# A change to a kernel

A Trainium2 kernel in raw Bass for eight cores. Each change is traced through the code before it is run; then its result is given, and at the end why.

## The inputs

From the reference program:

~~~python
kernel_name = 'mk_sandwich_d1_jaxref_1024_9a4362'
~~~

The reference program's inputs, by name, type and shape, before any split over the cores:

~~~text
L0_attn_x: float32 [8, 4096, 1024]
L0_attn_W_qkv: float32 [1024, 3072]
L0_attn_W_o: float32 [1024, 1024]
L0_ffn_w1: float32 [4096, 1024]
L0_ffn_b1: float32 [4096]
L0_ffn_w2: float32 [1024, 4096]
L0_ffn_b2: float32 [1024]
L0_ffn_gamma: float32 [1024]
L0_ffn_beta: float32 [1024]
~~~

## The kernel

This version passes the check below. Parts that the changes do not touch are left out, as marked.

~~~python
import numpy as np
import contextlib
import itertools
import concourse.bass as bass
import concourse.mybir as mybir
from concourse.bass_utils import run_bass_kernel_spmd
F32 = mybir.dt.float32
BF16 = mybir.dt.bfloat16
F16 = mybir.dt.float16
FP8 = mybir.dt.float8e4
I32 = mybir.dt.int32
AF = mybir.ActivationFunctionType
ALU = mybir.AluOpType
AX = mybir.AxisListType
M32 = 12582912.0
M16 = 1536.0
EPS = 1e-5
D = 1024
HID = 4096
NWP = 32
NX = 5
NF = 6
def build(NT=4096):
    T = NT // 128
    assert T == 32
    nc = bass.Bass("TRN2", target_bir_lowering=False)
    x_h = nc.dram_tensor("x", [NT, D], F32, kind="ExternalInput").ap()
    wqkv_h = nc.dram_tensor("w_qkv", [D, 3 * D], F32, kind="ExternalInput").ap()
    wo_h = nc.dram_tensor("w_o", [D, D], F32, kind="ExternalInput").ap()
    w1_h = nc.dram_tensor("w1p", [HID, D], F32, kind="ExternalInput").ap()
    b1_h = nc.dram_tensor("b1", [1, HID], F32, kind="ExternalInput").ap()
    w2_h = nc.dram_tensor("w2p", [HID, D], F32, kind="ExternalInput").ap()
    b2_h = nc.dram_tensor("b2", [1, D], F32, kind="ExternalInput").ap()
    gamma_h = nc.dram_tensor("gamma", [1, D], F32, kind="ExternalInput").ap()
    beta_h = nc.dram_tensor("beta", [1, D], F32, kind="ExternalInput").ap()
    out_h = nc.dram_tensor("out", [NT, D], F32, kind="ExternalOutput").ap()
    x1_h = nc.dram_tensor("x1s", [NT, D], F32, kind="Internal").ap()
    xq1s_h = nc.dram_tensor("xq1s", [T, 128, 512], F32, kind="Internal").ap()
    xq2s_h = nc.dram_tensor("xq2s", [4 * T, 128, 512], F32, kind="Internal").ap()
    es = contextlib.ExitStack()
    SB_BYTES = 212768
    arena = es.enter_context(nc.sbuf_tensor("arena", [128, SB_BYTES // 4], F32))
    base = (nc.sbuf_base - SB_BYTES + 31) // 32 * 32
    def at(name, off, shape, dt):
        return nc.alloc_sbuf_tensor_at(name, [128] + shape, dt, offset=base + off).ap()
    O_WQKV = 0
    O_WO = O_WQKV + 49152
    O_W1 = O_WO + 16384
    O_W2 = O_W1 + 32768
    O_X = O_W2 + 32768
    O_LT = O_X + NX * 4096
    O_WQT = O_LT + 4096
    O_KSQ = O_WQT + 3072
    O_H1F = O_KSQ + 4096
    O_KT = O_H1F + 8192
    O_KF = O_KT + 4096
    O_QF = O_KF + 2048
    O_H1T = O_QF + 4096
    O_V = O_H1T + 2048
    O_Y = O_V + 2048
    O_SBD = O_Y + 2048
    O_SC = O_SBD + 2048
    O_PC = O_SC + 4096
    O_MASK = O_PC + 16384
    O_IDENT = O_MASK + 256
    O_ONES = O_IDENT + 256
    O_ST = O_ONES + 512
    assert O_ST + 1792 <= SB_BYTES
    wq = at("wq", O_WQKV, [8, 1024], BF16)
    wk = at("wk", O_WQKV + 16384, [8, 1024], BF16)
    wv = at("wv", O_WQKV + 32768, [8, 1024], BF16)
# ... lines 72 to 76 left out
    xs = at("xs", O_X, [NX, 1024], F32)
    h1t = at("h1t", O_H1T, [1024], BF16)
    h1f = at("h1f", O_H1F, [4, 1024], BF16)
    kt = at("kt", O_KT, [2, 1024], BF16)
    kf = at("kf", O_KF, [8, 128], BF16)
    qf = at("qf", O_QF, [2, 8, 128], BF16)
    vt = at("vt", O_V, [1024], BF16)
    yf = at("yf", O_Y, [8, 128], BF16)
    sbd = at("sbd", O_SBD, [8, 128], BF16)
    scT = at("scT", O_SC, [2, 8, 128], BF16)
    ksq = at("ksq", O_KSQ, [1024], F32)
    junk = at("junk", O_SC, [512], BF16)
    pc = at("pc", O_PC, [4, 1024], F32)
    pc2 = at("pc2", O_W2, [8, 1024], F32)
    lt = at("lt", O_LT, [2, 1024], BF16)
    blk = at("blk", O_WQT, [512], F32)
    mask = at("mask", O_MASK, [128], BF16)
    ident = at("ident", O_IDENT, [128], BF16)
# ... lines 95 to 118 left out
    def cols(n):
        a = _sc[0]
        _sc[0] += n
        assert _sc[0] <= 448
        return st[:, a:a + n]
    epsv, eps2v, m16v = cols(1), cols(1), cols(1)
    bn1, mv1, sd1, r1, nb1 = cols(12), cols(4), cols(2), cols(2), cols(2)
    ssq, b0, sd2, r2 = cols(2), cols(1), cols(2), cols(1)
    bn3, mv3, sd3, c3 = cols(12), cols(2 * T), cols(2), cols(T)
    khs, ksd, rk = cols(16), cols(16), cols(16)
    kcm = cols(32)
# ... lines 130 to 136 left out
    def c1(ap, i):
        return ap[:, i:i + 1]
    PP = [es.enter_context(nc.psum_tensor(f"pp{i}", [128, 1024], F32)) for i in range(3)]
    PZ = es.enter_context(nc.psum_tensor("pz", [128, 1024], F32))
    PM = PZ[:, 0:512]
    PT = PM.bitcast(BF16)
    PSS = PZ[:, 512:1024]
    slots = itertools.count()
    slot = {}
    for key in (("K", 0), ("V", 0), ("K", 1), ("Q", 0, 0), ("Q", 0, 1)):
        slot[key] = next(slots)
    for t in range(T):
        u = t + 1
        if 2 <= u < T:
            slot["K", u] = next(slots)
        if u == T:
            for key in (("F", 0, 0), ("SC", t, 0), ("F", 0, 1), ("SC", t, 1),
# ... lines 154 to 160 left out
        if u % 2 == 0:
            slot["Q", u, 0] = next(slots)
            slot["Q", u, 1] = next(slots)
        slot["WO", t] = next(slots)
    for t in range(1, T):
        for j in range(4):
            slot["F", t, j] = next(slots)
    def nK(t):
        return slot["K", t]
    def nQ(t, g):
        return slot["Q", t - t % 2, g]
    def nV(t):
        return slot["V", t]
    def nSC(t, g):
        return slot["SC", t, g]
    def nY(t):
        return slot["Y", t]
    def nWO(t):
        return slot["WO", t]
    def nF(t, s):
        return slot["F", t, s]
    def pair(n):
        return PP[n % 3]
    def half(n, h):
        return PP[n % 3][:, h * 512:(h + 1) * 512]
    def sem(name):
        return es.enter_context(nc.semaphore(name))
    s_fr = [sem(f"pair_emptied{i}") for i in range(3)]
    def emptied(n, h=1):
        return 2 * (n // 3) + 1 + h
    def before(n, h=1):
        return 2 * (n // 3) - 1 + h
    s_xld = [sem(f"x_loaded{i}") for i in range(NF)]
    s_xst = [sem(f"x1_stored{i}") for i in range(NX)]
    s_ost = [sem(f"out_stored{i}") for i in range(NF)]
    s_kld = [sem(f"wk_loaded{i}") for i in range(8)]
    s_old = [sem(f"wo_loaded{i}") for i in range(8)]
    s_qld, s_vld = sem("wq_loaded"), sem("wv_loaded")
    s_kc, s_osum, s_oc = sem("wk_centred"), sem("wo_summed"), sem("wo_centred")
# ... lines 200 to 203 left out
    s_sd2, s_bn3, s_sd3 = sem("ln2_sd"), sem("ln3_stats"), sem("ln3_sd")
    s_ksq, s_ksr, s_ksd = sem("k_squares"), sem("k_sums"), sem("k_sd")
    s_blk = sem("blocks_stored")
    s_turn, s_tout = sem("pe_turned"), sem("turned_out")
    s_K, s_Q, s_V = sem("pe_k"), sem("pe_q"), sem("pe_v")
    s_sc, s_Y, s_upd, s_wo = sem("pe_scores"), sem("pe_y"), sem("pe_state"), sem("pe_wo")
    s_S = sem("state_out")
# ... lines 211 to 220 left out
    s_xq2ld = [[sem(f"xq2_loaded{i}_{s}") for s in range(4)] for i in range(3)]
    s_z, s_bn5, s_sd5, s_r5, s_zn, s_out = (sem("z_out"), sem("ln5_stats"), sem("ln5_sd"),
                                            sem("ln5_r"), sem("zn"), sem("out_ready"))
    sums_in = [4, 7, 4, 8, 4, 8, 4, 5] + [2, 3] * 4
    quants_in = [0] * 8 + [2, 3] * 4 + [3, 4] * 6 + [2]
    sums = iter([("sum", k, j) for k in range(2) for j in range(NWP)])
    quantizations = iter([("quant", k, j) for k in range(2) for j in range(NWP)])
    plan = []
# ... lines 229 to 231 left out
        plan.append([p for both in itertools.zip_longest(a, b) for p in both if p])
# ... lines 233 to 238 left out
    by_vector = {p for t, row in enumerate(plan)
                 for p in [x for x in row if x[0] == "sum"][by_scalar[t]:]}
# ... lines 241 to 243 left out
    def quants(t):
        return [p for p in plan[t] if p[0] == "quant"] if 0 <= t < T else []
# ... lines 246 to 249 left out
    def turned(tile):
        return tile.rearrange("p (a j m) -> p a m j", a=4, m=4)
    def h1_chunk(u, kk):
        return h1f[:, u % 4, kk * 128:(kk + 1) * 128]
    turns = [("H", 0), ("H", 1), ("K", 0), ("H", 2)]
    for t in range(T):
        turns += [("mean", k) for k in range(2) if t == last_sum[k] + 2]
        if t + 1 < T:
            turns.append(("K", t + 1))
        if t + 3 < T:
            turns.append(("H", t + 3))
    turn_no = {key: e for e, key in enumerate(turns)}
    place_of_x = [x % NX for x in range(T)] + [(2, 3, 4, 0, 1, NX)[i % NF] for i in range(T)]
    def x_buf(x):
        return xs[:, place_of_x[x]] if place_of_x[x] < NX else xmore[:]
    def x_landed(x):
        return s_xld[place_of_x[x]], 16 * place_of_x[:x + 1].count(place_of_x[x])
    def x1_landed(t):
        return s_xst[t % NX], 16 * (t // NX + 1)
    def out_landed(t):
        return s_ost[place_of_x[T + t]], 16 * (t // NF + 1)
    early = 3 * NWP
    def piece_buf(q):
        b = q % 12 if q < early else q % 4
        return (pc[:, b] if b < 4 else pc2[:, b - 4]), (s_wfirst if q < 12 else s_wld)[b]
# ... lines 275 to 281 left out
    def piece_src(p):
        j = p[2]
        return (w1_h, w2_h)[p[1]][j * 128:(j + 1) * 128, :]
    def piece_dst(p):
        j = p[2]
        return w1q[:, j // 4, (j % 4) * 1024:(j % 4 + 1) * 1024] if p[1] == 0 else w2q[:, j]
    es.enter_context(nc.Block())
    def pe_program(PE):
        def proj(u, n, w, sem_done, halves=(0, 1)):
            for h in halves:
                if before(n, h) > 0:
                    PE.wait_ge(s_fr[n % 3], before(n, h))
                for kk in range(8):
                    if u == 0 and w is wk and h == 0:
                        PE.wait_ge(s_kc, kk + 1)
                    mi = PE.matmul(half(n, h), lhsT=h1_chunk(u, kk),
                                   rhs=w[:, kk, h * 512:(h + 1) * 512],
                                   start=(kk == 0), stop=(kk == 7))
                mi.then_inc(sem_done, 1)
        def proj_q(u):
            for g in range(2):
                n = nQ(u, g)
                PE.wait_ge(s_fr[n % 3], before(n))
                for m in range(4):
                    f0 = (4 * g + m) * 128
                    for kk in range(8):
                        two = h1f[:, u % 4:u % 4 + 2]
                        rhs = two[:, :, kk * 128:(kk + 1) * 128]
                        mi = PE.matmul(pair(n)[:, m * 256:(m + 1) * 256]
                                       .rearrange("p (a n) -> p a n", a=2),
                                       lhsT=wq[:, kk, f0:f0 + 128],
                                       rhs=rhs,
                                       start=(kk == 0), stop=(kk == 7),
                                       skip_group_check=True)
                mi.then_inc(s_Q, 1)
        def h1_ready(u):
            PE.wait_ge(s_tout, turn_no["H", u] + 1)
        def turn_h1(f):
            PE.wait_ge(s_h1, f + 1)
            if turn_no["H", f] > 0:
                PE.wait_ge(s_tout, turn_no["H", f])
            for j in range(8):
                mi = PE.transpose(PT[:, j * 128:(j + 1) * 128],
                                  h1t[:, j * 128:(j + 1) * 128], ident[:])
            mi.then_inc(s_turn, 1)
        def turn_k(u):
            PE.wait_ge(s_fr[nK(u) % 3], emptied(nK(u)))
            if turn_no["K", u] > 0:
                PE.wait_ge(s_tout, turn_no["K", u])
            for j in range(8):
                mi = PE.transpose(PT[:, j * 128:(j + 1) * 128],
                                  kt[:, u % 2, j * 128:(j + 1) * 128], ident[:])
            mi.then_inc(s_turn, 1)
        def mean(k):
            PE.wait_ge(s_tot, k + 1)
            PE.wait_ge(s_tout, turn_no["mean", k])
            PE.matmul(PM[:, 0:1], lhsT=ones[:], rhs=c1(tot, k), start=True, stop=True,
                      skip_group_check=True).then_inc(s_turn, 1)
        def scores(t, g):
            n = nSC(t, g)
            PE.wait_ge(s_fr[n % 3], before(n))
            for h in range(8 * g, 8 * g + 8):
                par, j = h % 2, h // 2
                a = par * 512 + (j - 4 * g) * 128
                mi = PE.matmul(pair(n)[:, a:a + 128],
                               lhsT=kf[par * 64:par * 64 + 64, j, :],
                               rhs=qf[par * 64:par * 64 + 64, t % 2, j, :],
                               start=True, stop=True, tile_position=(par * 64, 0),
                               skip_group_check=True)
            mi.then_inc(s_sc, 1)
        def attend(t):
            n = nY(t)
            PE.wait_ge(s_fr[n % 3], before(n))
            if t == 0:
                PE.wait_ge(s_S0, 1)
            else:
                PE.wait_ge(s_S, 2 * t)
            for j in range(8):
                PE.matmul(pair(n)[:, j * 128:(j + 1) * 128], lhsT=sbd[:, j, :],
                          rhs=qf[:, t % 2, j, :], start=(j % 4 == 0), stop=False,
                          skip_group_check=True)
            PE.wait_ge(s_fr[nV(t) % 3], emptied(nV(t)))
            for g in range(2):
                PE.wait_ge(s_fr[nSC(t, g) % 3], emptied(nSC(t, g)))
                for h in range(8 * g, 8 * g + 8):
                    par, j = h % 2, h // 2
                    mi = PE.matmul(pair(n)[par * 64:par * 64 + 64, j * 128:(j + 1) * 128],
                                   lhsT=vt[:, h * 64:(h + 1) * 64], rhs=scT[:, par, j, :],
                                   start=False, stop=True, tile_position=(0, par * 64),
                                   skip_group_check=True)
                mi.then_inc(s_Y, 1)
        def state(t):
            for h in range(16):
                par, j = h % 2, h // 2
                mi = PE.matmul(PSS[par * 64:par * 64 + 64, j * 64:(j + 1) * 64],
                               lhsT=kt[:, t % 2, h * 64:(h + 1) * 64],
                               rhs=vt[:, h * 64:(h + 1) * 64],
                               start=(t == 0 and h < 2), stop=True,
                               tile_position=(0, par * 64), skip_group_check=True)
            mi.then_inc(s_upd, 1)
        def out_proj(t):
            n = nWO(t)
            PE.wait_ge(s_fr[nY(t) % 3], emptied(nY(t)))
            for h in range(2):
                PE.wait_ge(s_fr[n % 3], before(n, h))
                for kk in range(8):
                    if t == 0 and h == 0:
                        PE.wait_ge(s_oc, kk + 1)
                    mi = PE.matmul(half(n, h), lhsT=yf[:, kk, :],
                                   rhs=wo[:, kk, h * 512:(h + 1) * 512],
                                   start=(kk == 0), stop=(kk == 7))
                mi.then_inc(s_wo, 1)
# ... lines 394 to 416 left out
                                   rhs=w2q[:, kk, h * 512:(h + 1) * 512],
                                   start=(kk == 0), stop=(kk == 31))
                mi.then_inc(s_f2, 1)
        PE.wait_ge(s_cst, 2)
        turn_h1(0)
        turn_h1(1)
        h1_ready(0)
        proj(0, nK(0), wk, s_K)
        PE.wait_ge(s_vld, 16)
        proj(0, nV(0), wv, s_V)
        turn_k(0)
        turn_h1(2)
        h1_ready(1)
        proj(1, nK(1), wk, s_K)
        PE.wait_ge(s_qld, 16)
        proj_q(0)
        for t in range(T):
            u = t + 1
            if 2 <= u < T:
                h1_ready(u)
                proj(u, nK(u), wk, s_K)
            if u == T:
# ... lines 439 to 462 left out
                turn_k(u)
            else:
                ffn1(0, [3])
            out_proj(t)
            if t + 3 < T:
                turn_h1(t + 3)
        for t in range(T):
# ... lines 470 to 474 left out
    def dve_program(V):
        def ln1(t):
            xb = x_buf(t)
            V.wait_ge(*x_landed(t))
            V.bn_stats(out=bn1[:, 0:6], in_=xb[:, 0:512])
            V.bn_stats(out=bn1[:, 6:12], in_=xb[:, 512:1024])
            V.drain()
            V.bn_aggr(out=mv1[:, 2 * (t % 2):2 * (t % 2) + 2], in_=bn1[:]).then_inc(s_bn1, 1)
        def ln1_r(t):
            p = t % 2
            V.wait_ge(s_sd1, t + 1)
            V.reciprocal(out=c1(r1, p), in_=c1(sd1, p))
            V.drain()
            V.tensor_scalar(out=c1(nb1, p), in0=c1(mv1, 2 * p), scalar1=c1(r1, p),
                            scalar2=-1.0, op0=ALU.mult, op1=ALU.mult).then_inc(s_r1, 1)
        def x1(t):
            n = nWO(t)
            xb = xs[:, t % NX]
            V.wait_ge(s_sd2, t + 1)
            V.reciprocal(out=r2, in_=c1(sd2, t % 2))
            V.drain()
            for h in range(2):
                V.scalar_tensor_tensor(out=xb[:, h * 512:(h + 1) * 512], in0=half(n, h),
                                       scalar=r2, in1=xb[:, h * 512:(h + 1) * 512],
                                       op0=ALU.mult, op1=ALU.add).then_inc(s_fr[n % 3], 1)
        def ln3(t, again):
            if again:
                xb = x_buf(T + t)
                V.wait_ge(*x_landed(T + t))
            else:
                xb = xs[:, t % NX]
                V.drain()
            V.bn_stats(out=bn3[:, 0:6], in_=xb[:, 0:512])
            V.bn_stats(out=bn3[:, 6:12], in_=xb[:, 512:1024])
            V.drain()
            V.bn_aggr(out=mv3[:, 2 * t:2 * t + 2], in_=bn3[:]).then_inc(s_bn3, 1)
        def ln3_r(t):
            V.wait_ge(s_sd3, t + 1)
            V.reciprocal(out=c1(c3, t), in_=c1(sd3, t % 2))
        def centre_wo(kk):
            if kk < 4:
                V.wait_ge(s_old[kk], 16)
                V.tensor_reduce(out=c1(nmo, kk), in_=wost[:, kk], axis=AX.X, op=ALU.add)
                V.drain()
                V.tensor_scalar(out=c1(nmo, kk), in0=c1(nmo, kk), scalar1=-1.0 / D,
                                scalar2=None, op0=ALU.mult)
                V.drain()
            else:
                V.wait_ge(s_osum, kk - 3)
            V.tensor_scalar(out=wo[:, kk], in0=wost[:, kk], scalar1=c1(nmo, kk),
                            scalar2=None, op0=ALU.add).then_inc(s_oc, 1)
        def masks(t):
            if t >= 1:
                V.wait_ge(s_Y, 2 * t)
            for g in range(2):
                n = nSC(t, g)
                V.wait_ge(s_sc, 2 * t + g + 1)
                V.tensor_tensor(
                    out=scT[:, :, 4 * g:4 * g + 4, :],
                    in0=pair(n).rearrange("p (a j n) -> p a j n", a=2, j=4),
                    in1=mask[:].unsqueeze(1).unsqueeze(1).broadcast_to([128, 2, 4, 128]),
                    op=ALU.mult).then_inc(s_fr[n % 3], 2)
        def k_sums(t):
            V.wait_ge(s_ksq, t + 1)
            V.tensor_reduce(out=khs, in_=ksq[:].rearrange("p (h e) -> p h e", e=64),
                            axis=AX.X, op=ALU.add).then_inc(s_ksr, 1)
        def v_scaled(t):
            n = nV(t)
            V.wait_ge(s_ksd, t + 1)
            V.reciprocal(out=rk, in_=ksd)
            V.drain()
            V.wait_ge(s_V, 2 * t + 2)
            V.tensor_tensor(out=vt[:].rearrange("p (h e) -> p h e", e=64),
                            in0=pair(n).rearrange("p (h e) -> p h e", e=64),
                            in1=rk.unsqueeze(-1).broadcast_to([128, 16, 64]),
                            op=ALU.mult).then_inc(s_fr[n % 3], 2)
        def quant_piece(p):
            q = place[p]
            j = nqua[q]
            V.wait_ge(s_lt, j + 1)
            V.scalar_tensor_tensor(out=piece_dst(p), in0=piece_buf(q)[0],
                                   scalar=c1(th, p[1]), in1=lt[:, j % 2],
                                   op0=ALU.is_gt, op1=ALU.subtract,
                                   saturate=False).then_inc(s_q, 1)
        def piece_sum_v(p):
            q = place[p]
            buf, s_ld = piece_buf(q)
            V.wait_ge(s_ld, piece_landed(q))
            V.tensor_reduce(out=c1((acc1, acc2)[p[1]], p[2]), in_=buf, axis=AX.X, op=ALU.add,
                            apply_absolute_value=True).then_inc(s_absv, 1)
# ... lines 565 to 675 left out
        V.tensor_scalar(out=mask[:], in0=iid[:], scalar1=0, scalar2=None, op0=ALU.is_ge)
        V.tensor_scalar(out=ident[:], in0=iid[:], scalar1=0, scalar2=None, op0=ALU.is_equal)
# ... lines 678 to 682 left out
        for kk in range(8):
# ... lines 684 to 691 left out
                            in0=kst[:, kk].rearrange("p (h e) -> p h e", e=64),
                            in1=km.unsqueeze(-1).broadcast_to([128, 16, 64]),
                            op=ALU.subtract).then_inc(s_kc, 1)
        k_sums(0)
        ln1(2)
        v_scaled(0)
        ln1_r(2)
        V.memset(sbd[:], 0.0).then_inc(s_S0, 1)
        for kk in range(4):
            centre_wo(kk)
        for t in range(T + 1):
            u, f = t + 1, t + 3
            if t >= 1:
                x1(t - 1)
            if t < T:
                masks(t)
            if t == 0:
                centre_wo(4)
                centre_wo(5)
            if u < T:
                k_sums(u)
            for k in range(2):
# ... lines 714 to 720 left out
                quant_piece(p)
            if f < T:
                ln1(f)
            if 1 <= t <= 4:
                ln3(t - 1, False)
            if t == 0:
                centre_wo(6)
                centre_wo(7)
            if u < T:
                v_scaled(u)
            if f < T:
                ln1_r(f)
            if 1 <= t <= 4:
                ln3_r(t - 1)
            for p in mine[ahead:]:
                if p[0] == "quant":
                    quant_piece(p)
                else:
                    piece_sum_v(p)
            if t == T - 3:
                front_a(0)
                front_b(0)
            if t == T - 2:
# ... lines 744 to 774 left out
    def act_program(A):
        def ln1_sd(t):
            p = t % 2
            A.wait_ge(s_bn1, t + 1)
            A.activation(out=c1(sd1, p), in_=c1(mv1, 2 * p + 1), func=AF.Sqrt,
                         bias=epsv).then_inc(s_sd1, 1)
        def h1(t):
            A.wait_ge(s_r1, t + 1)
            if t >= 1:
                A.wait_ge(s_turn, turn_no["H", t - 1] + 1)
            A.activation(out=h1t[:], in_=x_buf(t), func=AF.Identity,
                         scale=c1(r1, t % 2), bias=c1(nb1, t % 2)).then_inc(s_h1, 1)
        def ln2_sd(t):
            n = nWO(t)
            A.wait_ge(s_wo, 2 * t + 1)
            A.activation(out=junk[:], in_=half(n, 0), func=AF.Square, accum_out=c1(ssq, 0))
            A.drain()
            A.activation(out=b0, in_=c1(ssq, 0), func=AF.Identity, scale=1.0 / D, bias=epsv)
            A.wait_ge(s_wo, 2 * t + 2)
            A.activation(out=junk[:], in_=half(n, 1), func=AF.Square, accum_out=c1(ssq, 1))
            A.drain()
            A.activation(out=c1(sd2, t % 2), in_=c1(ssq, 1), func=AF.Sqrt, scale=1.0 / D,
                         bias=b0).then_inc(s_sd2, 1)
        def ln3_sd(t):
            A.wait_ge(s_bn3, t + 1)
            A.activation(out=c1(sd3, t % 2), in_=c1(mv3, 2 * t + 1), func=AF.Sqrt,
                         scale=1.0 + EPS, bias=eps2v).then_inc(s_sd3, 1)
        def k_out(t):
            n = nK(t)
            if t >= 2:
                A.wait_ge(s_upd, t - 1)
            for h in range(2):
                A.wait_ge(s_K, 2 * t + h + 1)
                A.copy(out=kt[:, t % 2, h * 512:(h + 1) * 512],
                       in_=half(n, h)).then_inc(s_fr[n % 3], 1)
        def k_square(t):
            n = nK(t)
            A.wait_ge(s_fr[n % 3], emptied(n))
            if t >= 1:
                A.wait_ge(s_ksr, t)
            A.activation(out=ksq[:], in_=kt[:, t % 2], func=AF.Square).then_inc(s_ksq, 1)
        def q_out(u, g):
            n = nQ(u, g)
            A.wait_ge(s_Q, u + g + 1)
            A.copy(out=qf[:, :, 4 * g:4 * g + 4, :],
                   in_=pair(n)[:].rearrange("p (m a n) -> p a m n", m=4, a=2)
                   ).then_inc(s_fr[n % 3], 2)
        def turned_out(key):
            A.wait_ge(s_turn, turn_no[key] + 1)
            if key[0] == "H":
                ci = A.copy(out=h1f[:, key[1] % 4], in_=PT)
            elif key[0] == "K":
                ci = A.copy(out=kf[:], in_=PT.rearrange("p (j n) -> p j n", n=128))
            else:
                ci = A.copy(out=c1(wraw, key[1]), in_=PM[:, 0:1])
            ci.then_inc(s_tout, 1)
        def k_sd(t):
            A.wait_ge(s_ksr, t + 1)
            A.activation(out=ksd, in_=khs, func=AF.Sqrt, scale=1.0 / 64,
                         bias=epsv).then_inc(s_ksd, 1)
        def y_out(t):
            n = nY(t)
            for h in range(2):
                A.wait_ge(s_Y, 2 * t + h + 1)
                A.copy(out=yf[:, 4 * h:4 * h + 4, :],
                       in_=half(n, h).rearrange("p (j n) -> p j n", n=128)
                       ).then_inc(s_fr[n % 3], 1)
        def state_out(t):
            A.wait_ge(s_upd, t + 1)
            for par in range(2):
                pp = slice(par * 64, par * 64 + 64)
                A.copy(out=sbd[pp, :, par * 64:par * 64 + 64],
                       in_=PSS[pp, :].rearrange("p (j e) -> p j e", e=64)).then_inc(s_S, 1)
        def piece_sum(p):
            q = place[p]
            buf, s_ld = piece_buf(q)
            A.wait_ge(s_ld, piece_landed(q))
            A.activation(out=buf, in_=buf, func=AF.Abs,
                         accum_out=c1((acc1, acc2)[p[1]], p[2])).then_inc(s_abs, 1)
        def gelu(t, s):
            n = nF(t, s)
            A.wait_ge(s_f1, 4 * t + s + 1)
            if t >= 1:
                A.wait_ge(s_rnd, 4 * (t - 1) + s + 1)
            A.activation(out=gsb[:, s * 1024:(s + 1) * 1024], in_=pair(n)[:], func=AF.Gelu,
                         scale=c1(dq1, t % 4)).then_inc(s_fr[n % 3], 2)
        def seed(t, s):
            n = nF(t, s)
            if t == 0 and s <= 1:
                A.wait_ge(s_b1[s], 16)
            A.wait_ge(s_xq1, t + 1)
            A.wait_ge(s_fr[n % 3], before(n))
            A.activation(out=pair(n)[:], in_=b1b[:, s * 1024:(s + 1) * 1024],
                         func=AF.Identity, scale=c1(ss1, t % 4)).then_inc(s_seed, 1)
# ... lines 869 to 885 left out
        def wo_sum(kk):
            A.wait_ge(s_old[kk], 16)
            A.activation(out=wojk[:], in_=wost[:, kk], func=AF.Identity,
                         scale=-1.0 / D, accum_out=c1(nmo, kk)).then_inc(s_osum, 1)
            A.drain()
        A.wait_ge(s_cst, 1)
        for t in range(2):
            ln1_sd(t)
            h1(t)
            turned_out(("H", t))
        k_out(0)
        k_square(0)
        k_sd(0)
        ln1_sd(2)
        h1(2)
        turned_out(("K", 0))
        turned_out(("H", 2))
        k_out(1)
        k_square(1)
        q_out(0, 0)
        q_out(0, 1)
        wo_sum(4)
        wo_sum(5)
        for t in range(T):
            u, f = t + 1, t + 3
            now = [p for p in plan[t] if p[0] == "sum" and p not in by_vector]
            if t >= 1:
                ln2_sd(t - 1)
            if 1 <= t and t + 2 < T:
                turned_out(("H", t + 2))
            if 2 <= u < T:
                k_out(u)
                k_square(u)
            for k in range(2):
# ... lines 920 to 927 left out
                gelu(0, 2)
            for p in now[:1]:
                piece_sum(p)
            if t == 0:
                wo_sum(6)
            y_out(t)
            if t == 0:
                wo_sum(7)
            if u < T:
                k_sd(u)
            if f < T:
                ln1_sd(f)
            if 1 <= t <= 4:
                ln3_sd(t - 1)
            if t < T - 1:
                state_out(t)
            if u < T and u % 2 == 0:
# ... lines 945 to 954 left out
                turned_out(("K", u))
                if f < T:
                    h1(f)
            if u == T - 1:
                seed(0, 0)
        seed(1, 0)
        gelu(0, 3)
# ... lines 962 to 982 left out
    def sp_program(SP):
        def rows(ap, t):
            return ap[t * 128:(t + 1) * 128, :]
# ... lines 986 to 1010 left out
        def load(x):
            SP.dma_start(out=x_buf(x), in_=rows(x_h, x) if x < T else rows(x1_h, x - T)
                         ).then_inc(x_landed(x)[0], 16)
        def store_x1(t):
            n = nWO(t)
            SP.wait_ge(s_fr[n % 3], emptied(n))
            SP.dma_start(out=rows(x1_h, t), in_=xs[:, t % NX]).then_inc(s_xst[t % NX], 16)
        def load_piece(q):
            dst, s_ld = piece_buf(q)
            SP.dma_start(out=dst, in_=piece_src(pieces[q])).then_inc(s_ld, 16)
        def load_behind_sum(p):
            o = place[p]
            if o in behind:
                SP.wait_ge(s_absv if p in by_vector else s_abs, nsum[o] + 1)
                load_piece(behind[o])
        def load_behind_quant(p):
            if place[p] in behind:
                SP.wait_ge(s_q, nqua[place[p]] + 1)
                load_piece(behind[place[p]])
        load(0)
        load(1)
        for kk in range(8):
# ... lines 1033 to 1035 left out
        load(3)
        for t in range(T):
            f = t + 3
            if t >= 1:
                store_x1(t - 1)
                for p in plan[t - 1]:
                    if p[0] == "sum":
                        load_behind_sum(p)
                SP.wait_ge(s_xst[(t - 1) % NX], 16 * ((t - 1) // NX + 1))
                if t <= 4:
                    SP.wait_ge(s_bn3, t)
            load(t + 4)
            for p in quants(t):
                load_behind_quant(p)
# ... lines 1050 to 1092 left out
        for kk in range(8):
# ... lines 1094 to 1152 left out
~~~

## The check

Each version is built for the chip and then run in the instruction-level simulator with its race detector on. The run must end, and the outputs must be finite and agree with the reference within bounds. A version can fail by a data race, a semaphore race, a deadlock, NaN or inf, wrong values, a read of memory that it has not written, or a refusal by the build. The simulator fills memory that was never written with NaN and refuses most reads of bytes that still belong to an earlier tile.

## Change 1, to the kernel above

~~~diff
--- before.py
+++ after.py
@@ -20,6 +20,7 @@
 NWP = 32
 NX = 5
 NF = 6
+LATE = 6
 def build(NT=4096):
     T = NT // 128
     assert T == 32
@@ -81,7 +82,11 @@
     kf = at("kf", O_KF, [8, 128], BF16)
     qf = at("qf", O_QF, [2, 8, 128], BF16)
     vt = at("vt", O_V, [1024], BF16)
+    vtmore = at("vtmore", O_W1 + 28672, [1024], BF16)
+    ktmore = at("ktmore", O_W1 + 30720, [1024], BF16)
     yf = at("yf", O_Y, [8, 128], BF16)
+    yfmore = at("yfmore", O_W1 + 22528, [8, 128], BF16)
+    xearly = at("xearly", O_W1 + 24576, [1024], F32)
     sbd = at("sbd", O_SBD, [8, 128], BF16)
     scT = at("scT", O_SC, [2, 8, 128], BF16)
     ksq = at("ksq", O_KSQ, [1024], F32)
@@ -143,11 +148,17 @@
     PSS = PZ[:, 512:1024]
     slots = itertools.count()
     slot = {}
-    for key in (("K", 0), ("V", 0), ("K", 1), ("Q", 0, 0), ("Q", 0, 1)):
+    for key in (("K", 0), ("K", 1), ("V", 0), ("V", 1), ("K", 2), ("Q", 0, 0), ("Q", 0, 1),
+                ("SC", 0, 0), ("SC", 0, 1), ("V", 2), ("Y", 0),
+                ("K", 3), ("SC", 1, 0), ("SC", 1, 1), ("Q", 2, 0), ("Y", 1), ("Q", 2, 1),
+                ("WO", 0),
+                ("SC", 2, 0), ("V", 3), ("SC", 2, 1), ("K", 4), ("Y", 2), ("WO", 1),
+                ("SC", 3, 0), ("V", 4), ("SC", 3, 1), ("Q", 4, 0), ("Y", 3), ("Q", 4, 1),
+                ("WO", 2)):
         slot[key] = next(slots)
-    for t in range(T):
+    for t in range(4, T):
         u = t + 1
-        if 2 <= u < T:
+        if u < T:
             slot["K", u] = next(slots)
         if u == T:
             for key in (("F", 0, 0), ("SC", t, 0), ("F", 0, 1), ("SC", t, 1),
@@ -161,7 +172,10 @@
         if u % 2 == 0:
             slot["Q", u, 0] = next(slots)
             slot["Q", u, 1] = next(slots)
-        slot["WO", t] = next(slots)
+        if t <= LATE:
+            slot["WO", t - 1] = next(slots)
+        if t >= LATE:
+            slot["WO", t] = next(slots)
     for t in range(1, T):
         for j in range(4):
             slot["F", t, j] = next(slots)
@@ -190,8 +204,8 @@
         return 2 * (n // 3) + 1 + h
     def before(n, h=1):
         return 2 * (n // 3) - 1 + h
-    s_xld = [sem(f"x_loaded{i}") for i in range(NF)]
-    s_xst = [sem(f"x1_stored{i}") for i in range(NX)]
+    s_xld = [sem(f"x_loaded{i}") for i in range(NF + 1)]
+    s_xst = [sem(f"x1_stored{i}") for i in range(NF + 1)]
     s_ost = [sem(f"out_stored{i}") for i in range(NF)]
     s_kld = [sem(f"wk_loaded{i}") for i in range(8)]
     s_old = [sem(f"wo_loaded{i}") for i in range(8)]
@@ -221,8 +235,8 @@
     s_xq2ld = [[sem(f"xq2_loaded{i}_{s}") for s in range(4)] for i in range(3)]
     s_z, s_bn5, s_sd5, s_r5, s_zn, s_out = (sem("z_out"), sem("ln5_stats"), sem("ln5_sd"),
                                             sem("ln5_r"), sem("zn"), sem("out_ready"))
-    sums_in = [4, 7, 4, 8, 4, 8, 4, 5] + [2, 3] * 4
-    quants_in = [0] * 8 + [2, 3] * 4 + [3, 4] * 6 + [2]
+    sums_in = [0, 4, 5, 7, 5, 6, 5, 6] + [2, 4] * 4 + [2]
+    quants_in = [0] * 9 + [3] * 10 + [3, 4] * 4 + [3, 3]
     sums = iter([("sum", k, j) for k in range(2) for j in range(NWP)])
     quantizations = iter([("quant", k, j) for k in range(2) for j in range(NWP)])
     plan = []
@@ -251,21 +265,37 @@
         return tile.rearrange("p (a j m) -> p a m j", a=4, m=4)
     def h1_chunk(u, kk):
         return h1f[:, u % 4, kk * 128:(kk + 1) * 128]
-    turns = [("H", 0), ("H", 1), ("K", 0), ("H", 2)]
+    def k_buf(u):
+        if u == 2:
+            return ktmore[:]
+        return kt[:, u if u < 2 else (u + 1) % 2]
+    def v_buf(u):
+        return vtmore[:] if u in (1, 3) else vt[:]
+    def y_buf(t):
+        return yfmore if t < LATE and t % 2 == 1 else yf
+    def x1_first(t):
+        if t > LATE:
+            return [t - 1]
+        return [t - 2] if t >= 2 else []
+    turns = [("H", 0), ("H", 1), ("K", 0), ("H", 2), ("H", 3)]
     for t in range(T):
         turns += [("mean", k) for k in range(2) if t == last_sum[k] + 2]
         if t + 1 < T:
             turns.append(("K", t + 1))
-        if t + 3 < T:
+        if 1 <= t and t + 3 < T:
             turns.append(("H", t + 3))
     turn_no = {key: e for e, key in enumerate(turns)}
-    place_of_x = [x % NX for x in range(T)] + [(2, 3, 4, 0, 1, NX)[i % NF] for i in range(T)]
+    EARLY = NF
+    place_of_x = [x if x < NX else EARLY if x == NX else (x - 1) % NX for x in range(T)]
+    place_of_x += [(1, 2, 3, 4, 0, NX)[i % NF] for i in range(T)]
     def x_buf(x):
+        if place_of_x[x] == EARLY:
+            return xearly[:]
         return xs[:, place_of_x[x]] if place_of_x[x] < NX else xmore[:]
     def x_landed(x):
         return s_xld[place_of_x[x]], 16 * place_of_x[:x + 1].count(place_of_x[x])
     def x1_landed(t):
-        return s_xst[t % NX], 16 * (t // NX + 1)
+        return s_xst[place_of_x[t]], 16 * place_of_x[:t + 1].count(place_of_x[t])
     def out_landed(t):
         return s_ost[place_of_x[T + t]], 16 * (t // NF + 1)
     early = 3 * NWP
@@ -287,19 +317,29 @@
         return w1q[:, j // 4, (j % 4) * 1024:(j % 4 + 1) * 1024] if p[1] == 0 else w2q[:, j]
     es.enter_context(nc.Block())
     def pe_program(PE):
+        def first_keys():
+            for kk in range(8):
+                PE.wait_ge(s_kc, kk + 1)
+                for u in range(2):
+                    if kk == 0:
+                        h1_ready(u)
+                    for h in range(2):
+                        mi = PE.matmul(half(nK(u), h), lhsT=h1_chunk(u, kk),
+                                       rhs=wk[:, kk, h * 512:(h + 1) * 512],
+                                       start=(kk == 0), stop=(kk == 7))
+                        if kk == 7:
+                            mi.then_inc(s_K, 1)
         def proj(u, n, w, sem_done, halves=(0, 1)):
             for h in halves:
                 if before(n, h) > 0:
                     PE.wait_ge(s_fr[n % 3], before(n, h))
                 for kk in range(8):
-                    if u == 0 and w is wk and h == 0:
-                        PE.wait_ge(s_kc, kk + 1)
                     mi = PE.matmul(half(n, h), lhsT=h1_chunk(u, kk),
                                    rhs=w[:, kk, h * 512:(h + 1) * 512],
                                    start=(kk == 0), stop=(kk == 7))
                 mi.then_inc(sem_done, 1)
-        def proj_q(u):
-            for g in range(2):
+        def proj_q(u, gs=(0, 1)):
+            for g in gs:
                 n = nQ(u, g)
                 PE.wait_ge(s_fr[n % 3], before(n))
                 for m in range(4):
@@ -330,7 +370,7 @@
                 PE.wait_ge(s_tout, turn_no["K", u])
             for j in range(8):
                 mi = PE.transpose(PT[:, j * 128:(j + 1) * 128],
-                                  kt[:, u % 2, j * 128:(j + 1) * 128], ident[:])
+                                  k_buf(u)[:, j * 128:(j + 1) * 128], ident[:])
             mi.then_inc(s_turn, 1)
         def mean(k):
             PE.wait_ge(s_tot, k + 1)
@@ -366,7 +406,7 @@
                 for h in range(8 * g, 8 * g + 8):
                     par, j = h % 2, h // 2
                     mi = PE.matmul(pair(n)[par * 64:par * 64 + 64, j * 128:(j + 1) * 128],
-                                   lhsT=vt[:, h * 64:(h + 1) * 64], rhs=scT[:, par, j, :],
+                                   lhsT=v_buf(t)[:, h * 64:(h + 1) * 64], rhs=scT[:, par, j, :],
                                    start=False, stop=True, tile_position=(0, par * 64),
                                    skip_group_check=True)
                 mi.then_inc(s_Y, 1)
@@ -374,8 +414,8 @@
             for h in range(16):
                 par, j = h % 2, h // 2
                 mi = PE.matmul(PSS[par * 64:par * 64 + 64, j * 64:(j + 1) * 64],
-                               lhsT=kt[:, t % 2, h * 64:(h + 1) * 64],
-                               rhs=vt[:, h * 64:(h + 1) * 64],
+                               lhsT=k_buf(t)[:, h * 64:(h + 1) * 64],
+                               rhs=v_buf(t)[:, h * 64:(h + 1) * 64],
                                start=(t == 0 and h < 2), stop=True,
                                tile_position=(0, par * 64), skip_group_check=True)
             mi.then_inc(s_upd, 1)
@@ -387,7 +427,7 @@
                 for kk in range(8):
                     if t == 0 and h == 0:
                         PE.wait_ge(s_oc, kk + 1)
-                    mi = PE.matmul(half(n, h), lhsT=yf[:, kk, :],
+                    mi = PE.matmul(half(n, h), lhsT=y_buf(t)[:, kk, :],
                                    rhs=wo[:, kk, h * 512:(h + 1) * 512],
                                    start=(kk == 0), stop=(kk == 7))
                 mi.then_inc(s_wo, 1)
@@ -417,22 +457,74 @@
                                    rhs=w2q[:, kk, h * 512:(h + 1) * 512],
                                    start=(kk == 0), stop=(kk == 31))
                 mi.then_inc(s_f2, 1)
+        def scores_ready(t, g):
+            if g == 0:
+                PE.wait_ge(s_tout, turn_no["K", t] + 1)
+            PE.wait_ge(s_fr[nQ(t, g) % 3], emptied(nQ(t, g)))
         PE.wait_ge(s_cst, 2)
         turn_h1(0)
         turn_h1(1)
-        h1_ready(0)
-        proj(0, nK(0), wk, s_K)
+        first_keys()
+        turn_k(0)
         PE.wait_ge(s_vld, 16)
         proj(0, nV(0), wv, s_V)
-        turn_k(0)
         turn_h1(2)
-        h1_ready(1)
-        proj(1, nK(1), wk, s_K)
+        proj(1, nV(1), wv, s_V)
+        h1_ready(2)
+        proj(2, nK(2), wk, s_K)
         PE.wait_ge(s_qld, 16)
         proj_q(0)
-        for t in range(T):
+        scores_ready(0, 0)
+        scores(0, 0)
+        turn_h1(3)
+        scores_ready(0, 1)
+        scores(0, 1)
+        proj(2, nV(2), wv, s_V, (0,))
+        attend(0)
+        state(0)
+        proj(2, nV(2), wv, s_V, (1,))
+        turn_k(1)
+        h1_ready(3)
+        proj(3, nK(3), wk, s_K)
+        scores_ready(1, 0)
+        scores(1, 0)
+        scores_ready(1, 1)
+        scores(1, 1)
+        proj_q(2, (0,))
+        attend(1)
+        state(1)
+        proj_q(2, (1,))
+        turn_k(2)
+        out_proj(0)
+        turn_h1(4)
+        scores_ready(2, 0)
+        scores(2, 0)
+        proj(3, nV(3), wv, s_V)
+        scores_ready(2, 1)
+        scores(2, 1)
+        h1_ready(4)
+        proj(4, nK(4), wk, s_K)
+        attend(2)
+        state(2)
+        turn_k(3)
+        out_proj(1)
+        turn_h1(5)
+        scores_ready(3, 0)
+        scores(3, 0)
+        proj(4, nV(4), wv, s_V)
+        scores_ready(3, 1)
+        scores(3, 1)
+        h1_ready(5)
+        proj_q(4, (0,))
+        attend(3)
+        state(3)
+        proj_q(4, (1,))
+        turn_k(4)
+        out_proj(2)
+        turn_h1(6)
+        for t in range(4, T):
             u = t + 1
-            if 2 <= u < T:
+            if u < T:
                 h1_ready(u)
                 proj(u, nK(u), wk, s_K)
             if u == T:
@@ -463,7 +555,10 @@
                 turn_k(u)
             else:
                 ffn1(0, [3])
-            out_proj(t)
+            if t <= LATE:
+                out_proj(t - 1)
+            if t >= LATE:
+                out_proj(t)
             if t + 3 < T:
                 turn_h1(t + 3)
         for t in range(T):
@@ -489,7 +584,7 @@
                             scalar2=-1.0, op0=ALU.mult, op1=ALU.mult).then_inc(s_r1, 1)
         def x1(t):
             n = nWO(t)
-            xb = xs[:, t % NX]
+            xb = x_buf(t)
             V.wait_ge(s_sd2, t + 1)
             V.reciprocal(out=r2, in_=c1(sd2, t % 2))
             V.drain()
@@ -502,7 +597,7 @@
                 xb = x_buf(T + t)
                 V.wait_ge(*x_landed(T + t))
             else:
-                xb = xs[:, t % NX]
+                xb = x_buf(t)
                 V.drain()
             V.bn_stats(out=bn3[:, 0:6], in_=xb[:, 0:512])
             V.bn_stats(out=bn3[:, 6:12], in_=xb[:, 512:1024])
@@ -523,10 +618,10 @@
                 V.wait_ge(s_osum, kk - 3)
             V.tensor_scalar(out=wo[:, kk], in0=wost[:, kk], scalar1=c1(nmo, kk),
                             scalar2=None, op0=ALU.add).then_inc(s_oc, 1)
-        def masks(t):
+        def masks(t, gs=(0, 1)):
             if t >= 1:
                 V.wait_ge(s_Y, 2 * t)
-            for g in range(2):
+            for g in gs:
                 n = nSC(t, g)
                 V.wait_ge(s_sc, 2 * t + g + 1)
                 V.tensor_tensor(
@@ -544,7 +639,9 @@
             V.reciprocal(out=rk, in_=ksd)
             V.drain()
             V.wait_ge(s_V, 2 * t + 2)
-            V.tensor_tensor(out=vt[:].rearrange("p (h e) -> p h e", e=64),
+            if t in (2, 3):
+                V.wait_ge(s_upd, t - 1)
+            V.tensor_tensor(out=v_buf(t).rearrange("p (h e) -> p h e", e=64),
                             in0=pair(n).rearrange("p (h e) -> p h e", e=64),
                             in1=rk.unsqueeze(-1).broadcast_to([128, 16, 64]),
                             op=ALU.mult).then_inc(s_fr[n % 3], 2)
@@ -692,22 +789,51 @@
                             in0=kst[:, kk].rearrange("p (h e) -> p h e", e=64),
                             in1=km.unsqueeze(-1).broadcast_to([128, 16, 64]),
                             op=ALU.subtract).then_inc(s_kc, 1)
+        ln1(2)
         k_sums(0)
-        ln1(2)
-        v_scaled(0)
         ln1_r(2)
         V.memset(sbd[:], 0.0).then_inc(s_S0, 1)
-        for kk in range(4):
+        v_scaled(0)
+        ln1(3)
+        k_sums(1)
+        ln1_r(3)
+        v_scaled(1)
+        k_sums(2)
+        centre_wo(0)
+        masks(0)
+        centre_wo(1)
+        v_scaled(2)
+        centre_wo(2)
+        centre_wo(3)
+        masks(1)
+        for kk in range(4, 8):
             centre_wo(kk)
-        for t in range(T + 1):
+        k_sums(3)
+        ln1(4)
+        ln1_r(4)
+        for p in plan[1]:
+            if p in by_vector:
+                piece_sum_v(p)
+        for t in (2, 3):
+            mine = [p for p in plan[t] if p in by_vector]
+            masks(t, (0,))
+            x1(t - 2)
+            v_scaled(t + 1)
+            masks(t, (1,))
+            ln1(t + 3)
+            ln3(t - 2, False)
+            if t == 2:
+                k_sums(4)
+            ln1_r(t + 3)
+            ln3_r(t - 2)
+            for p in mine:
+                piece_sum_v(p)
+        for t in range(4, T + 1):
             u, f = t + 1, t + 3
-            if t >= 1:
-                x1(t - 1)
+            for w in x1_first(t):
+                x1(w)
             if t < T:
                 masks(t)
-            if t == 0:
-                centre_wo(4)
-                centre_wo(5)
             if u < T:
                 k_sums(u)
             for k in range(2):
@@ -721,22 +847,21 @@
                 quant_piece(p)
             if f < T:
                 ln1(f)
-            if 1 <= t <= 4:
-                ln3(t - 1, False)
-            if t == 0:
-                centre_wo(6)
-                centre_wo(7)
+            if 4 <= t <= 5:
+                ln3(t - 2, False)
             if u < T:
                 v_scaled(u)
             if f < T:
                 ln1_r(f)
-            if 1 <= t <= 4:
-                ln3_r(t - 1)
+            if 4 <= t <= 5:
+                ln3_r(t - 2)
             for p in mine[ahead:]:
                 if p[0] == "quant":
                     quant_piece(p)
                 else:
                     piece_sum_v(p)
+            if t == LATE:
+                x1(t - 1)
             if t == T - 3:
                 front_a(0)
                 front_b(0)
@@ -801,20 +926,22 @@
                          scale=1.0 + EPS, bias=eps2v).then_inc(s_sd3, 1)
         def k_out(t):
             n = nK(t)
-            if t >= 2:
-                A.wait_ge(s_upd, t - 1)
+            if t >= 3:
+                A.wait_ge(s_upd, t - 2 if t <= 4 else t - 1)
             for h in range(2):
                 A.wait_ge(s_K, 2 * t + h + 1)
-                A.copy(out=kt[:, t % 2, h * 512:(h + 1) * 512],
+                A.copy(out=k_buf(t)[:, h * 512:(h + 1) * 512],
                        in_=half(n, h)).then_inc(s_fr[n % 3], 1)
         def k_square(t):
             n = nK(t)
             A.wait_ge(s_fr[n % 3], emptied(n))
             if t >= 1:
                 A.wait_ge(s_ksr, t)
-            A.activation(out=ksq[:], in_=kt[:, t % 2], func=AF.Square).then_inc(s_ksq, 1)
+            A.activation(out=ksq[:], in_=k_buf(t), func=AF.Square).then_inc(s_ksq, 1)
         def q_out(u, g):
             n = nQ(u, g)
+            if u >= 2:
+                A.wait_ge(s_Y, 2 * u)
             A.wait_ge(s_Q, u + g + 1)
             A.copy(out=qf[:, :, 4 * g:4 * g + 4, :],
                    in_=pair(n)[:].rearrange("p (m a n) -> p a m n", m=4, a=2)
@@ -836,7 +963,7 @@
             n = nY(t)
             for h in range(2):
                 A.wait_ge(s_Y, 2 * t + h + 1)
-                A.copy(out=yf[:, 4 * h:4 * h + 4, :],
+                A.copy(out=y_buf(t)[:, 4 * h:4 * h + 4, :],
                        in_=half(n, h).rearrange("p (j n) -> p j n", n=128)
                        ).then_inc(s_fr[n % 3], 1)
         def state_out(t):
@@ -888,32 +1015,90 @@
             A.activation(out=wojk[:], in_=wost[:, kk], func=AF.Identity,
                          scale=-1.0 / D, accum_out=c1(nmo, kk)).then_inc(s_osum, 1)
             A.drain()
+        def sums_of(t):
+            return [p for p in plan[t] if p[0] == "sum" and p not in by_vector]
         A.wait_ge(s_cst, 1)
         for t in range(2):
             ln1_sd(t)
             h1(t)
             turned_out(("H", t))
         k_out(0)
+        ln1_sd(2)
         k_square(0)
-        k_sd(0)
-        ln1_sd(2)
         h1(2)
         turned_out(("K", 0))
-        turned_out(("H", 2))
+        k_sd(0)
         k_out(1)
         k_square(1)
+        turned_out(("H", 2))
+        ln1_sd(3)
+        k_sd(1)
+        h1(3)
+        k_out(2)
+        k_square(2)
         q_out(0, 0)
+        k_sd(2)
         q_out(0, 1)
+        turned_out(("H", 3))
         wo_sum(4)
+        y_out(0)
+        state_out(0)
         wo_sum(5)
-        for t in range(T):
+        turned_out(("K", 1))
+        wo_sum(6)
+        k_out(3)
+        k_square(3)
+        wo_sum(7)
+        y_out(1)
+        q_out(2, 0)
+        state_out(1)
+        k_sd(3)
+        ln1_sd(4)
+        now = sums_of(1)
+        for p in now[:2]:
+            piece_sum(p)
+        q_out(2, 1)
+        turned_out(("K", 2))
+        h1(4)
+        for p in now[2:]:
+            piece_sum(p)
+        ln2_sd(0)
+        turned_out(("H", 4))
+        now = sums_of(2)
+        for p in now:
+            piece_sum(p)
+        k_out(4)
+        y_out(2)
+        k_square(4)
+        ln1_sd(5)
+        ln3_sd(0)
+        state_out(2)
+        turned_out(("K", 3))
+        k_sd(4)
+        h1(5)
+        ln2_sd(1)
+        turned_out(("H", 5))
+        now = sums_of(3)
+        for p in now[:2]:
+            piece_sum(p)
+        y_out(3)
+        q_out(4, 0)
+        ln1_sd(6)
+        ln3_sd(1)
+        state_out(3)
+        for p in now[2:]:
+            piece_sum(p)
+        q_out(4, 1)
+        turned_out(("K", 4))
+        h1(6)
+        for t in range(4, T):
             u, f = t + 1, t + 3
-            now = [p for p in plan[t] if p[0] == "sum" and p not in by_vector]
-            if t >= 1:
-                ln2_sd(t - 1)
-            if 1 <= t and t + 2 < T:
+            now = sums_of(t)
+            for w in x1_first(t):
+                ln2_sd(w)
+            if t + 2 < T:
                 turned_out(("H", t + 2))
-            if 2 <= u < T:
+            if u < T:
                 k_out(u)
                 k_square(u)
             for k in range(2):
@@ -928,17 +1113,13 @@
                 gelu(0, 2)
             for p in now[:1]:
                 piece_sum(p)
-            if t == 0:
-                wo_sum(6)
             y_out(t)
-            if t == 0:
-                wo_sum(7)
             if u < T:
                 k_sd(u)
             if f < T:
                 ln1_sd(f)
-            if 1 <= t <= 4:
-                ln3_sd(t - 1)
+            if 4 <= t <= 5:
+                ln3_sd(t - 2)
             if t < T - 1:
                 state_out(t)
             if u < T and u % 2 == 0:
@@ -955,6 +1136,8 @@
                 turned_out(("K", u))
                 if f < T:
                     h1(f)
+            if t == LATE:
+                ln2_sd(t - 1)
             if u == T - 1:
                 seed(0, 0)
         seed(1, 0)
@@ -1014,7 +1197,7 @@
         def store_x1(t):
             n = nWO(t)
             SP.wait_ge(s_fr[n % 3], emptied(n))
-            SP.dma_start(out=rows(x1_h, t), in_=xs[:, t % NX]).then_inc(s_xst[t % NX], 16)
+            SP.dma_start(out=rows(x1_h, t), in_=x_buf(t)).then_inc(x1_landed(t)[0], 16)
         def load_piece(q):
             dst, s_ld = piece_buf(q)
             SP.dma_start(out=dst, in_=piece_src(pieces[q])).then_inc(s_ld, 16)
@@ -1036,14 +1219,23 @@
         load(3)
         for t in range(T):
             f = t + 3
+            done = x1_first(t)
+            if t == LATE + 1:
+                done = [t - 2, t - 1]
+            for w in done:
+                store_x1(w)
             if t >= 1:
-                store_x1(t - 1)
                 for p in plan[t - 1]:
                     if p[0] == "sum":
                         load_behind_sum(p)
-                SP.wait_ge(s_xst[(t - 1) % NX], 16 * ((t - 1) // NX + 1))
-                if t <= 4:
-                    SP.wait_ge(s_bn3, t)
+            for w in done:
+                SP.wait_ge(*x1_landed(w))
+            if 2 <= t <= 5:
+                SP.wait_ge(s_bn3, t - 1)
+            if t == 0:
+                SP.wait_ge(s_qld, 16)
+            if t == 1:
+                SP.wait_ge(s_kc, 8)
             load(t + 4)
             for p in quants(t):
                 load_behind_quant(p)
~~~

### Trace

1. Hunks in order.
- `LATE = 6`; new tiles at O_W1: `yfmore` +22528 (2048 B), `xearly` +24576 (4096), `vtmore` +28672 (2048), `ktmore` +30720 (2048), ending at 32768, the end of the W1 region.
- PSUM slot table rewritten for tiles 0-3; WO slots delayed by one tile up to LATE.
- `s_xld` and `s_xst` grow; `sums_in` and `quants_in` are replanned.
- `k_buf`, `v_buf`, `y_buf`, `x1_first`, the turn order and `place_of_x` change.
- PE, V and A programs are unrolled for tiles 0-3; SP's loop body changes.

2. Plan counts. New sums: 0+4+5+7+5+6+5+6=38, then (2+4)*4=24 gives 62, plus 2 gives 64. Quants: 9 zeros, 10*3=30, (3+4)*4=28, 6: 64, over 9+10+8+2=29 rows. Old quants: 24+42-... 8 zeros, 20, 42, 2 = 64. Both are 64. New quants begin in row 9; sums of k=0 (32) end in row 6 (0+4+5+7+5+6=27 by row 5, 32 by row 6).

3. W1 bytes. w1q is [8, 4096] 1-byte, so piece j//4 row at 4096 B. +22528 lies in row 5, pieces from j=20 up. Quants of k=0 begin at t=9, and j=20 comes near row 15. `yfmore` is last read by out_proj(5) at t=6 and `xearly` by store of x1(5) at t=7. What else lives at O_W1 early (the wk, wo staging, `kst`, `wost`, `wojk`) is declared in left-out lines; `O_W1` could hold wost or kst. SP waits `s_qld` before load(4), and `s_kc` 8 before load(5), the load into `xearly`. That suggests `kst` covers `xearly`'s bytes, and s_kc 8 means kst has been fully read by the centring. `vtmore` first written by v_scaled(1), DVE, after the centring loop on the same engine; `ktmore` by k_out(2), Activation, behind s_K 5, which PE issues after first_keys has waited s_kc 8. `yfmore` by y_out(1), behind s_Y 3, likewise. All four are consistent with kst underneath.

4. PSUM slots. n: K0=0, K1=1, V0=2, V1=3, K2=4, Q00=5, Q01=6, SC00=7, SC01=8, V2=9, Y0=10, K3=11, SC10=12, SC11=13, Q20=14, Y1=15, Q21=16, WO0=17, SC20=18, V3=19, SC21=20, K4=21, Y2=22, WO1=23, SC30=24, V4=25, SC31=26, Q40=27, Y3=28, Q41=29, WO2=30.
PE order of allocation must match per pair: first_keys uses 0,1; V0=2; V1=3 (after K0 emptied); K2=4 (K1); Q00=5 (V0 emptied); Q01=6 (V1); SC00=7 (K2); SC01=8 (Q00); V2 h0=9 (Q01); Y0=10 (SC00); V2 h1; K3=11 (SC01); SC10=12 (V2); SC11=13 (Y0); Q20=14 (K3); Y1=15 (SC10); Q21=16 (SC11); WO0=17 (Q20); SC20=18 (Y1); V3=19 (Q21); SC21=20 (WO0); K4=21 (SC20); Y2=22 (V3); WO1=23 (SC21); SC30=24 (K4); V4=25 (Y2); SC31=26 (WO1); Q40=27 (SC30); Y3=28 (V4); Q41=29 (SC31); WO2=30 (Q40).

5. Does PE deadlock? V1 at n=3 needs s_fr[0]≥2: k_out(0). Q00 needs v_scaled(0): DVE order ln1(2), k_sums(0), ln1_r(2), memset, v_scaled(0). It waits k_sd(0) on Activation. Activation: k_out(0), ln1_sd(2), k_square(0), h1(2) (s_r1 3; and s_turn of H1, done), turned_out(K0), k_sd(0). turn_k(0) comes right after first_keys. turned_out(K0) needs s_turn 3. Good. turn_h1(2) waits s_tout 3. Turn order H0,H1,K0,H2,H3,K1,H4,K2,H5,K3,H6,K4 against the list: t=0: K1; t=1: K2 then H4. The list gives K1 (t=0), then t=1: K2, H4; t=2: K3, H5; t=3: K4, H6. PE order: H3, K1, K2, H4, K3, H5, K4, H6. It matches: `turn_k(2)`, `out_proj(0)`, `turn_h1(4)`. Activation: K1, K2, H4, K3, H5, K4, then H6 at loop t=4 (`turned_out(("H", t+2))`). Means are at last_sum+2; last_sum[0]=6 gives t=8, later than the unrolled part.

6. DVE/Activation deadlock, first stage. Q01 needs V1 emptied: v_scaled(1) after ln1(3), k_sums(1), ln1_r(3). k_sums(1) needs k_square(1), which waits s_ksr 1; placed after k_sd(0), k_out(1). ln1_r(3) needs ln1_sd(3), after turned_out(H2), which needs turn_h1(2) on PE, which needs h1(2) and V0 issued (s_vld). Fine. k_sd(1) follows and then h1(3) waits s_r1 4, delivered; s_turn of H2 met. k_out(2) needs s_K 6: PE K2 after h1_ready(2) and K1 emptied. Good. k_square(2) waits s_ksr 2. k_sums(2) on DVE overwrites khs: was k_sd(1) done reading? v_scaled(1) waited s_ksd 2 first. Good. q_out(0,0) needs s_Q 1: V0 emptied. k_sd(2) writes ksd after v_scaled(1)? k_sd(2) waits s_ksr 3, which follows v_scaled(1)'s reciprocal in DVE order, with the two full instructions behind it and s_fr of V1 known via Q01 only later. The same relation in the old loop was k_sums(u) after v_scaled(u-1), so detection relies on in-order DVE completion.
k_sums(0) follows ln1(2); k_sd(0) precedes k_out(1). Next, k_sums(1) overwrites khs after v_scaled(0) waited s_ksd 1. Closed.

7. Second stage. scores(0,0) waits K0 turned and Q00 emptied and K2 emptied. turn_h1(3) needs s_h1 4, s_tout 4 (turned H2). scores(0,1): Q01 emptied. masks(0) waits s_sc 1, 2, behind centre_wo(0); fine. DVE centre_wo(1), then v_scaled(2): s_ksd 3, s_V 6, and `t in (2,3)`: s_upd 1. V2 h1 issued after state(0) on PE. attend(0): needs SC00 emptied, s_S0, nV(0), masks both. OK. v_scaled(2) writes vt, last read by state(0): s_upd 1. v_scaled(3) writes vtmore, last read by state(1): s_upd 2. v_scaled(4) writes vt, read by state(2): guard absent. s_V 10 needs proj(4, V4), which PE issues after state(2), so s_V 10 implies state(2) ended, because matmuls complete in program order. Likewise v_scaled(t≥5), where v_buf(4)=v_buf(5)=vt, and V5 placement in the loop is as before.

8. kt. k_buf: 0→0, 1→1, 2→more, 3→(4%2)=0, 4→1, 5→0, 6→1. k_out(3) waits s_upd 1: state(0). k_out(4) waits s_upd 2: state(1). k_out(5) waits s_upd 4: state(3), which read kt0. k_out(6): 5, state(4). kt also read by turn_k, earlier than state on PE for the same tile. Good.

9. kf single buffer: turned_out(K1) writes after turn_k(1), which follows scores(0,1) on PE. turn_k(2) after scores(1,1); K3 after scores(2,1); K4 after scores(3,1). Good. h1f mod 4: turned_out(H4) overwrites tile 0, whose readers (Q 0, K0, V0) precede. H5 overwrites h1f1: readers V1, Q0 precede. H6 overwrites 2: V2, Q(2) both before. H7 at t=4 overwrites 3: V3, Q21 earlier. proj_q(4) reads tiles 4,5: `two = h1f[:, 0:2]`, H5 ready via h1_ready(5). proj_q(2) reads 2,3: fine.

10. qf single pair. q_out(2,·) writes both halves; PE readers of qf for tile 1: scores(1), attend(1). `A.wait_ge(s_Y, 2*u)` = 4: both attend(1) groups. Issue order: Q20 computed before attend(1), Q21 waits SC11 emptied. WO0=17 needs Q20 emptied, after attend(1). q_out(4) waits s_Y 8. For later u, s_Y 2u needs attend(u-1) before q_out(u): u=t+1, q_out after y_out(t), which waits s_Y 2t+2 = 2u. Closed.

11. scT: masks(1) waits s_Y 2; masks(2,(0,)) s_Y 4. Activation's junk at O_SC shares scT: ln2_sd(0) writes junk [512] BF16 = bytes 0..1023 = scT[par 0, j 0..3]. When could scT hold live scores? masks(t, g 0) writes j 0..3 for both par. The old order ran ln2_sd(t-1) before masks(t) naturally: x1(t-1) waits s_sd2 before masks(t). Now on DVE for t=2: `masks(t,(0,))` then `x1(t-2)`. So masks(2,g0) writes scT[0, 0:4] and ln2_sd(0) writes junk there. Question: does anything order them? masks(2,0) waits s_Y 4 and s_sc 5. ln2_sd(0) waits s_wo 1, 2. PE: out_proj(0), turn_h1(4), scores(2,0). turn_h1(4) does not need ln2_sd(0): it waits s_h1 5 and s_tout. h1(4) precedes ln2_sd(0). scores(2,0) waits K2 turned, Q20 emptied, Y1 emptied (n=18), none needing ln2_sd(0). scores(2,0) issues right behind out_proj(0), so ln2_sd(0) on Activation and masks(2,0) on DVE may run concurrently over the same bytes; attend(2) then reads scT with squared values. The junk placement may differ: `junk` is printed as `at("junk", O_SC, [512], BF16)` and the diff leaves it alone; scT is at O_SC too.

12. Correction check: could left-out lines rebind `junk`? Lines 95-118 are unseen, between the printed alias and its use; the printed definition places it at O_SC, and no diff line moves it. Then what ordering kept the old code legal? Old: masks(t) follows x1(t-1), which waits s_sd2 t, so junk writes precede; and ln2_sd(t-1) waits s_wo, whose out_proj(t-1) follows attend(t-1) reading scT. The new loop for t≥4 runs x1_first before masks, keeping that. For t=2 and 3 masks(g0) runs before x1(t-2), dropping it.

13. Is there a hidden order ln2_sd(0) → masks(2,0)? PE waits before scores(2,0): out_proj(0) needs s_oc 1-8, yf. scores(2,0)'s s_tout for K2: Activation ran turned_out(K2) before ln2_sd(0). turn_h1(4) only waits s_tout through K2. No. The reverse, masks(2,0) → ln2_sd(0)? ln2_sd(0) waits only s_wo. Unordered. Moreover attend(2) reading scT against ln2_sd(0): Activation reaches y_out(2) later, no order before; V3 needs h1_ready(3) and Q21; s_fr SC21 n=20 needs WO0 emptied by x1(0), thus ln2_sd(0) precedes attend(2). So the write pair itself is the race. For t=3: ln2_sd(1) follows out_proj(1), and masks(3,0) precedes x1(1): the same. Also t=5..6: at t==LATE, ln2_sd(5) and x1(5) come at the end of the loop body, after masks(6), junk against scT: out_proj(5) then out_proj(6) after attend(6), so scT reads have ended.

14. Remaining: x buffers. place: x0-4→0-4, x5→6, x6→0, x7→1. load(6) at t=2 follows store_x1(0), s_bn3 1: good. place_of_x[T+t] reuse at the end lies partly in left-out lines (final, fetch), not guessed. sp_program lines are partly left out.

15. Weighing. Slot order, turns, K/V/Q/Y buffers hold. The one fault is junk over scT: DVE's masks(2, g 0) and Activation's Square output in ln2_sd(0) touch the same 1024 bytes with no semaphore between, likely close in time. The race detector is expected to report a data race in tile 2; wrong scores would be the consequence otherwise.

Verdict before the run: it fails with a data race (chance of passing: 14 in 100).

### Result

The version failed with a data race.

~~~text
RaceCondition: Single-core race (core 0)
WRITE(scT_64) without proper synchronization with prior op WRITE(junk_66) which is Activation instruction #54, but this WRITE is only synchronized with Activation instructions through #51.
Prior Instruction I-13988 : ACT Activation out=[dt.bfloat16@junk_66_set:[[512, 128], [1, 512]], dt.float32@st_74_set+25:[[448, 128], [1, 1]]] in=[dt.float32@pp2_set:[[1024, 128], [1, 512]], 0, 1, 0] func=ActivationFunctionType.Square 
Current Instruction I-10327 : DVE TensorTensor out=[dt.bfloat16@scT_64_set:[[2048, 128], [1024, 2], [1, 512]]] in=[dt.float32@pp0_set:[[1024, 128], [1, 1024]], dt.bfloat16@mask_71_set:[[128, 128], [0, 2], [0, 4], [1, 128]]] op=AluOpType.mult  update:S[pair_emptied0]+=2
~~~

## Trying a fix

Steps 11 and 13 found it: WRITE(junk_66), Activation #54 on pp2, is `ln2_sd(0)` on slot 17; WRITE(scT_64) on pp0 is `masks(2, (0,))` on slot 18, synchronized only through #51. `x1(t - 2)`, waiting `s_sd2`, must come first, also for tile 3.

~~~diff
--- before.py
+++ after.py
@@ -817,6 +817,6 @@
         for t in (2, 3):
             mine = [p for p in plan[t] if p in by_vector]
+            x1(t - 2)
             masks(t, (0,))
-            x1(t - 2)
             v_scaled(t + 1)
             masks(t, (1,))
~~~

In `x1` the wait for `s_sd2` covers both Square writes before scT is rewritten. No cycle arises: `out_proj(0)` and `out_proj(1)` precede `scores(2, 0)` and `scores(3, 0)` on PE, and neither needs those masks. Slots 17 to 20 are then emptied in order and no semaphore total changes. The remaining risk is a later fault, hidden until now, in the new plan or the W1 tiles, partly in left-out lines; passing is more likely than not. Chance of passing: 71 in 100.

The patched version failed with a data race.

~~~text
RaceCondition: Single-core race (core 0)
WRITE(st_74) without proper synchronization with prior op READ(st_74) which is DVE instruction #186, but this WRITE is only synchronized with DVE instructions through #184.
Prior Instruction I-10522 : DVE TensorScalarPtr out=[dt.float32@xearly_62_set+512:[[1024, 128], [1, 512]]] in=[dt.float32@pp2_set+512:[[1024, 128], [1, 512]], dt.float32@st_74_set+30:[[448, 128], [1, 1]], dt.float32@xearly_62_set+512:[[1024, 128], [1, 512]]] op0=AluOpType.mult reverse0=False op1=AluOpType.add reverse1=False apply_transpose=False is_tensor_scalar_addr=False is_scalar_tensor_tensor=True is_tensor_tensor_scan=False negate_second_output=False  update:S[pair_emptied2]++1
Current Instruction I-10524 : DVE Reciprocal out=[dt.float32@st_74_set+30:[[448, 128], [1, 1]]] in=[dt.float32@st_74_set+28:[[448, 128], [1, 1]]] 
~~~

### A second try, on top of the first

The run shows the first fault gone; another that it hid now shows. The READ of st_74 column 30, `r2`, is DVE #186, the h = 1 `scalar_tensor_tensor` of `x1(5)`: only tile 5 uses xearly_62. The WRITE is the reciprocal of `x1(6)`, from sd2 column 28, synchronized only through #184. The change added `if t == LATE: x1(t - 1)` at the end of body 6, and body 7 opens with `x1_first(7)` = [6]. So both calls meet with nothing completing the first one's reads; the wait for `s_sd2` does not cover them. A drain between them has to complete those reads, and it leaves all counts alone. On Activation, `ln2_sd(5)` and `ln2_sd(6)` also meet, but the drains inside `ln2_sd` stand before `b0` and ssq column 1 are rewritten.

~~~diff
--- before.py
+++ after.py
@@ -863,4 +863,5 @@
             if t == LATE:
                 x1(t - 1)
+                V.drain()
             if t == T - 3:
                 front_a(0)
~~~

The drain lets `x1(5)` finish reading `r2` before `x1(6)` overwrites it. It waits only for earlier Vector work, so it adds no cycle, and it changes no semaphore or space total. The other `x1` calls have further Vector work and waits between them. From tile 8 on the attention order matches the old loop; what remains is the shifted quantization plan, the W1 tiles' later reuse and the left-out second phase, where another fault may hide. Chance of passing: 76 in 100.

The patched version passed the check.

The run confirms both cures together; neither was run alone in a passing version, and the patched version was not run on a chip. The first makes `masks(t, (0,))` of tiles 2 and 3 wait for `ln2_sd(t - 2)`, giving up that overlap. By the printed offsets, `junk` could likely move behind `blk` at `O_WQT + 2048` instead, if no tile in the left-out lines lies there. The drain orders the two `x1` calls; a second `r2` column would also serve.

## Why change 1 failed

Before the change, `x1(t - 1)` stood ahead of `masks(t)`, and its `s_sd2` wait protected the shared bytes. The Trainium skill's big picture page gives the rule: unsynchronised access by independent engines is a hazard. On a chip (not run) a late Square could replace masked scores that `attend(2)` reads. `r2` needs its own rule: program order on the Vector engine alone does not complete a compute instruction's read; the old loop kept Vector drains and waits between `x1` calls.

The trace in hindsight. The forecast of a data race was right, and steps 11 and 13 decided it. Step 13 is false in "turn_h1(4) only waits s_tout through K2": it also waits `s_h1` 5, as step 11 had said, and that wait probably explains the message's #51. The finding stands, since `h1(4)` precedes `ln2_sd(0)`. Step 15 is false in "The one fault": the second run showed another, on `r2`. Step 13 had placed `x1(5)` at the end of body 6, but checked only `junk` against scT there, not the scalar that the next `x1` rewrites. Step 12's doubt about a hidden rebinding of `junk` is settled by the first message. Step 3's suggestion that `kst` lies under the new tiles rested on left-out lines. The slot numbers in step 4 recount correctly. Step 5's first listing of the turns is wrong in putting H4 before K2, H5 before K3 and H6 before K4; the step's own recount corrects it. Step 6 is false in saying that the reuse of `ksd` relies on in-order DVE completion: the `V.drain()` after the reciprocal in `v_scaled` completes that read before the following `k_sums` counts `s_ksr`. The overlap for tile 3, which step 13 names, is gone in the patched version.

To carry over. When a reordering moves an instruction ahead of another whose semaphore wait used to precede it on that engine, list every buffer at the same offset under another name, scratch outputs included, and check that the dropped wait was not what kept their writers apart. Where it brings two calls of one helper together, check each single-buffered scalar that the second call rewrites.
